# A change to a kernel

A Trainium2 kernel in raw Bass for eight cores. Each change is traced through the code before it is run; then its result is given, and at the end why.

## The inputs

From the reference program:

~~~python
kernel_name = 'mk_seq_preln_d2_jaxref_1024_8b3606'
~~~

The reference program's inputs, by name, type and shape, before any split over the cores:

~~~text
L0_attn_x: float32 [8, 2048, 1024]
L0_attn_Wq: float32 [1024, 1024]
L0_attn_bq: float32 [1024]
L0_attn_Wk: float32 [1024, 1024]
L0_attn_bk: float32 [1024]
L0_attn_Wv: float32 [1024, 1024]
L0_attn_bv: float32 [1024]
L0_attn_Wo: float32 [1024, 1024]
L0_attn_bo: float32 [1024]
L0_attn_decay_params: float32 [16, 2]
L0_attn_mix_weights: float32 [16, 2]
L0_ffn_weight: float32 [1024, 1024]
L0_ffn_bias: float32 [1024]
L1_attn_Wq: float32 [1024, 1024]
L1_attn_bq: float32 [1024]
L1_attn_Wk: float32 [1024, 1024]
L1_attn_bk: float32 [1024]
L1_attn_Wv: float32 [1024, 1024]
L1_attn_bv: float32 [1024]
L1_attn_Wo: float32 [1024, 1024]
L1_attn_bo: float32 [1024]
L1_attn_ln_gamma: float32 [1024]
L1_attn_ln_beta: float32 [1024]
L1_ffn_w_gate: float32 [2816, 1024]
L1_ffn_w_up: float32 [2816, 1024]
L1_ffn_w_down: float32 [1024, 2816]
~~~

## The kernel

This version passes the check below. Parts that the changes do not touch are left out, as marked.

~~~python
import numpy as np
import ml_dtypes
from contextlib import ExitStack
import concourse.bass as bass
import concourse.mybir as mybir
from concourse.bass_utils import run_bass_kernel_spmd
F32 = mybir.dt.float32
BF16 = mybir.dt.bfloat16
F16 = mybir.dt.float16
AF = mybir.ActivationFunctionType
ALU = mybir.AluOpType
AX = mybir.AxisListType
BFNP = ml_dtypes.bfloat16
T = 2048
D = 1024
NT = T // 128
NC = D // 128
NH = 16
NHP = 8
LNEPS = 1e-5
# ... lines 21 to 27 stand in the diff
WU_AT = DN2_AT + (NI - ND) * D * 2
class Space:
    def __init__(self, nc, prefix, at):
        self.nc, self.prefix, self.at = nc, prefix, at
    def __call__(self, name, shape, dtype):
        size = int(np.prod(shape[1:])) * mybir.dt.size(dtype)
        t = self.nc.alloc_sbuf_tensor_at(self.prefix + name, shape, dtype, offset=self.at)
        self.at += (size + 31) // 32 * 32
        assert self.at <= SB_END, (self.prefix + name, self.at)
        return t
class Tally:
    def __init__(self, nc, name):
        self.sem = nc.alloc_semaphore(name)
        self.n = 0
    def up(self):
        self.n += 1
        return 1
class Common:
    def __init__(self, nc):
        sp = Space(nc, "c_", SB_LOW)
# ... lines 48 to 66 stand in the diff
        self.w_loaded = nc.alloc_semaphore("ffn_weights_in")
        self.w_turned = nc.alloc_semaphore("ffn_weights_turned")
def layer_norm_stats(v, x, lst, c, bn, mean_var):
    for i in range(2):
        v.bn_stats(lst[:, c + 6 * i:c + 6 * i + 6], x[:, i * 512:(i + 1) * 512]).then_inc(bn.sem, bn.up())
# ... lines 72 to 76 left out
def block_scales(v, dv, xg, bm, nblk, qmax, eps):
    v.wait_ge(dv.sem, dv.n)
    v.tensor_reduce(bm[:, 0:nblk].unsqueeze(2), xg, AX.X, ALU.max,
                    apply_absolute_value=True).then_inc(dv.sem, dv.up())
# ... lines 81 to 88 left out
def quant_fp6(v, dv, x_ap, out_ap, scr, nblk, done, blk=32):
    W = nblk * blk
    bm, q = scr["bm"], scr["q8"]
# ... lines 92 to 102 left out
    v.tensor_tensor(qg, xg, rb, ALU.mult, saturate=False).then_inc(dv.sem, dv.up())
# ... lines 104 to 107 left out
class Prep:
    def __init__(self, nc, nm, at, jobs, slab, quant, blk):
        sb = Space(nc, nm, at)
        self.units = [(w, s, c, s0, ww) for w, s, nch, width, ww in jobs
                      for c in range(nch) for s0 in range(0, width, ww)]
# ... lines 113 to 115 left out
        self.scr["bm"] = sb("bm", [128, 3 * slab // blk], F32)
# ... lines 117 to 120 left out
        self.stored = [nc.alloc_semaphore(f"{nm}stored{i}") for i in range(2)]
    def load(self, sp, i):
        w, s, c, s0, ww = self.units[i]
        if i >= 2:
            sp.wait_ge(self.quantised, i - 1)
        sp.dma_start(out=self.wch[i % 2][:, 0:ww],
                     in_=w.ap()[c * 128:(c + 1) * 128, s0:s0 + ww]).then_inc(self.loaded[i % 2], 16)
    def sync_units(self, sp, a, b):
        if a == 0:
            self.load(sp, 0)
        for i in range(a, min(b, len(self.units))):
            if i + 1 < len(self.units):
                self.load(sp, i + 1)
            w, s, c, s0, ww = self.units[i]
            sp.wait_ge(self.quantised, i + 1)
            sp.dma_start(out=s.ap()[c * 128:(c + 1) * 128, s0:s0 + ww],
                         in_=self.wqb[i % 2][:, 0:ww]).then_inc(self.stored[i % 2], 16)
# ... lines 138 to 147 left out
    def sync_end(self, sp):
        n = len(self.units)
        sp.wait_ge(self.stored[0], 16 * ((n + 1) // 2))
        sp.wait_ge(self.stored[1], 16 * (n // 2))
class Prep4:
    def __init__(self, nc, nm, at, jobs):
        sb = Space(nc, nm, at)
        self.units = [(w, s, c, s0, ww) for w, s, nch, width, ww in jobs
                      for c in range(nch) for s0 in range(0, width, ww)]
# ... lines 157 to 159 left out
        self.bm = [sb(f"bm{i}", [128, 192], F32) for i in range(2)]
# ... lines 161 to 163 left out
        self.stored = [nc.alloc_semaphore(f"{nm}stored{i}") for i in range(4)]
        self.step = [nc.alloc_semaphore(f"{nm}lane_steps{i}") for i in range(2)]
        self.quantised = nc.alloc_semaphore(nm + "quantised")
    def load(self, sp, i):
        w, s, c, s0, ww = self.units[i]
        if i >= 4:
            sp.wait_ge(self.quantised, i - 3)
        sp.dma_start(out=self.wch[i % 4][:, 0:ww],
                     in_=w.ap()[c * 128:(c + 1) * 128, s0:s0 + ww]).then_inc(self.loaded[i % 4], 16)
    def sync_units(self, sp, turn, nturn, first):
        n = len(self.units)
        for i in range(3):
            self.load(sp, i)
        for i in range(n):
            if i + 3 < n:
                self.load(sp, i + 3)
            w, s, c, s0, ww = self.units[i]
            sp.wait_ge(self.quantised, i + 1)
            sp.dma_start(out=s.ap()[c * 128:(c + 1) * 128, s0:s0 + ww],
                         in_=self.wqb[i % 4][:, 0:ww]).then_inc(self.stored[i % 4], 16)
# ... lines 184 to 190 stand in the diff
            sp.wait_ge(self.stored[b], 16 * len(range(b, len(self.units), 4)))
    def lane(self, v, lane):
        for u in range(lane, len(self.units), 2):
            ww = self.units[u][4]
            nb, k, sem = ww // 16, 7 * (u // 2), self.step[lane]
            y, q, mag, bm, x = self.y[lane], self.q[lane], self.mag[lane], self.bm[lane], self.wch[u % 4]
# ... lines 197 to 201 left out
            v.tensor_reduce(bm[:, 0:nb].unsqueeze(2), xg, AX.X, ALU.max, apply_absolute_value=True).then_inc(sem, 1)
# ... lines 203 to 237 left out
def advance(steps, n):
    for _ in range(n):
        next(steps, None)
def build_fused():
    nc = bass.Bass("TRN2", target_bir_lowering=False)
    x0 = nc.dram_tensor("x", [T, D], F32, kind="ExternalInput")
    y = nc.dram_tensor("y", [T, D], F32, kind="ExternalOutput")
    x2 = nc.dram_tensor("xs2", [T, D], F32, kind="Internal")
    x3 = nc.dram_tensor("xs3", [T, D], F32, kind="Internal")
    def attn_dram(layer, pre):
# ... lines 248 to 254 stand in the diff
            d["gtab"] = nc.dram_tensor(pre + "gtab", [NH, NG], F16, kind="Internal")
        else:
# ... lines 257 to 259 left out
    dA = attn_dram(0, "a0_")
    f0_w = nc.dram_tensor("f0_w", [D, D], F32, kind="ExternalInput")
    f0_b = nc.dram_tensor("f0_b_row", [1, D], F32, kind="ExternalInput")
    f0_stg = nc.dram_tensor("f0_stg", [D, D], BF16, kind="Internal")
    dC = attn_dram(1, "a1_")
    f1_wg = nc.dram_tensor("f1_wg", [I_DIM, D], F32, kind="ExternalInput")
    f1_wu = nc.dram_tensor("f1_wu", [I_DIM, D], F32, kind="ExternalInput")
    f1_wd = nc.dram_tensor("f1_wd", [D, I_DIM], F32, kind="ExternalInput")
    stg_g = nc.dram_tensor("f1_stg_g", [I_DIM, D], BF16, kind="Internal")
    stg_u = nc.dram_tensor("f1_stg_u", [I_DIM, D], BF16, kind="Internal")
    stg_d = nc.dram_tensor("f1_stg_dn", [D, I_DIM], BF16, kind="Internal")
    cm = Common(nc)
    prep = Prep(nc, "p0_", cm.wo_at, [(f0_w, f0_stg, NC, D, D)], D, quant_fp6, 32)
    heads(nc, dv, "a0_", 0, cm, dA, x0, prep)
    rows0(nc, cm, dA, dC, x0, x2, f0_stg, f0_b)
    prep = Prep4(nc, "p1_", SB_END - 42 * 1024, [(f1_wd, stg_d, NC, I_DIM, 704), (f1_wg, stg_g, NI, D, D),
# ... lines 276 to 284 left out
def heads(nc, dv, pre, layer, cm, dram, x_d, prep):
    ctx = ExitStack()
    sb = Space(nc, pre, cm.rest)
    def ps(name, shape, dtype=F32):
        return ctx.enter_context(nc.psum_tensor(pre + name, shape, dtype))
    def sem(name):
        return nc.alloc_semaphore(pre + name)
# ... lines 292 to 313 stand in the diff
    psS = [ps("psS0", [128, 1024]), ps("psS1", [128, 1024])]
    pA, pB, pj = [ps("pA0", [128, 512]), ps("pA1", [128, 512])], ps("pB", [128, 512]), ps("pj", [128, 512])
    ptr = [pA[0].bitcast(BF16), pB.bitcast(BF16)]
    def pqk(i):
        return pA[1] if i < 8 and i % 2 else pj
    c_in = sem("consts_in")
# ... lines 320 to 328 stand in the diff
        vp, ve = sem("v_projected"), sem("v_copied")
        mk = sem("masked")
        dm_in, dist_in = sem("decays_in"), sem("dist_in")
        mix_v, mix_a = sem("mix_vector"), sem("mix_scalar")
# ... lines 333 to 344 stand in the diff
            if hp < 2 and layer == 1:
                continue
            if hp >= 2:
                g.wait_ge(qk, 8 * (hp - 1))
            for j, src in enumerate((dram["wqT"], dram["wkT"])):
# ... lines 350 to 359 stand in the diff
        for h2 in range(2):
            h = 2 * hp + h2
            sp.dma_start(out=emask[hp % 2][:, h2 * 4096:h2 * 4096 + 3968],
                         in_=bass.AP(dram["gtab"], h * NG, [[1, 128], [1, 3968]])).then_inc(em_in[hp % 2], 16)
    def sync_heads(sp):
        def load_x(t):
            if t >= 4:
                sp.wait_ge(u_s, t - 3)
            sp.dma_start(out=xt[t % 4], in_=x_d.ap()[t * 128:(t + 1) * 128, :]).then_inc(x_in[t % 4], 16)
        if layer == 0:
            load_x(0)
            sp.dma_start(out=eye[:], in_=cm.eye_d.ap()).then_inc(eye_in, 16)
# ... lines 372 to 381 stand in the diff
            sp.wait_ge(g_v, 4)
            sp.dma_start(out=dram["gtab"].ap(), in_=gtab).then_inc(tab_out, 16)
# ... lines 384 to 389 stand in the diff
                sp.dma_start(out=cm.wdT[1][:, n * D:(n + 1) * D], in_=prep.units[0][1].ap()[:, c * 128:(c + 1) * 128],
                             transpose=True).then_inc(cm.w_loaded, 16)
            prep.sync_units(sp, turn, NI - ND, 4 * NC)
            prep.sync_end(sp)
    def vector_heads(v):
# ... lines 395 to 407 left out
        def table(k):
            cw = min(1024, NG - 1024 * k)
            v.wait_ge(g_a, 2 * k + 2)
            v.tensor_tensor(gtab[:, 1024 * k:1024 * k + cw], gtmp[0][:, 0:cw], gtmp[1][:, 0:cw], ALU.add).then_inc(g_v, 1)
        def stats(t):
            v.wait_ge(x_in[t % 4], 16 * (t // 4 + 1))
            if t >= 2:
                v.wait_ge(u_s, t - 1)
            layer_norm_stats(v, xt[t % 4], lst, (t % 2) * 16, cm.bn, mv_s)
        def normalise(t):
            c0 = (t % 2) * 16
            v.wait_ge(rstd_s, t + 1)
            if t >= 2:
# ... lines 421 to 431 stand in the diff
            units = prep.vector_units(v, dv, 0, len(prep.units))
            stats(0)
            for t in range(NT):
# ... lines 435 to 458 stand in the diff
            if hp >= 2:
                v.wait_ge(sc, 64 * (hp - 1))
            v.tensor_scalar(qkb[j][hp % 2][:, ts * 512:(ts + 1) * 512], pqk(i)[:],
                            (bq, bk)[j][:, hp:hp + 1], None, ALU.add).then_inc(qe, 1)
        if layer == 0:
            for g in range(NSTEP):
                hp, qb, kc = g // 64, g // 16 % 4, g % 16
                if g % 64 == 0:
                    v.wait_ge(em_in[hp % 2], 32 * (hp // 2 + 1))
                c0 = (T - 1) + qb * 512 - kc * 128
                m3 = msk[g % NM][:].rearrange("p (h w) -> p h w", h=2)
                p3 = psS[g % 2][:].rearrange("p (h w) -> p h w", h=2)
                em = emask[hp % 2][:]
# ... lines 472 to 474 left out
                    v.wait_ge(ex, g - NM + 1)
                v.tensor_tensor(m3, p3, e3, ALU.mult).then_inc(mk, 1)
# ... lines 477 to 483 stand in the diff
            for h in range(64):
                advance(units, 2)
                if h % 2 == 0 and h >= 2:
                    weigh(h // 2 - 1)
                advance(units, 8)
                if h < 56:
                    qk_copy(8 + h)
            for _ in units:
                pass
        weigh(31)
    def scalar_heads(s):
# ... lines 495 to 501 left out
        def u_copy(t):
            s.wait_ge(tr, t + 1)
            s.activation(out=u_fm[:].rearrange("p (c w) -> p c w", c=NC)[:, :, t * 128:(t + 1) * 128],
                         in_=ptr[t % 2][:].rearrange("p (c w) -> p c w", c=NC), func=AF.Identity,
                         bias=np.float32(0.0)).then_inc(cp, 1)
        def qk_copy(i):
            hp, (j, ts) = i // 8, GROUPS[i % 8]
            s.wait_ge(qk, i + 1)
            if hp >= 2:
                s.wait_ge(sc, 64 * (hp - 1))
            s.activation(out=qkb[j][hp % 2][:, ts * 512:(ts + 1) * 512], in_=pqk(i)[:], func=AF.Identity,
                         bias=(bq, bk)[j][:, hp:hp + 1]).then_inc(qe, 1)
        def table(k):
            cw = min(1024, NG - 1024 * k)
            if k == 0:
                s.wait_ge(dist_in, 16)
            else:
                s.wait_ge(g_v, k)
# ... lines 520 to 532 stand in the diff
                    s.activation(out=dm[:, 2:4], in_=dm[:, 2:4], func=AF.Exp).then_inc(mix_a, 1)
                if t == 6:
                    s.wait_ge(mix_v, 6)
                    s.activation(out=dm[:, 2:4], in_=dm[:, 2:4], func=AF.Ln).then_inc(mix_a, 1)
# ... lines 537 to 543 stand in the diff
        def recip(b):
            s.wait_ge(pvd, 16 * (b + 1))
            s.activation(out=lsum[:], in_=pB[:], func=AF.Ln).then_inc(lnd, 1)
            s.wait_ge(lnd, b + 1)
            if b:
                s.wait_ge(at, b)
            s.activation(out=rec[:], in_=lsum[:], func=AF.Exp, scale=np.float32(-1.0)).then_inc(rc, 1)
        for g in range(NSTEP):
            if g >= NE:
                s.wait_ge(pvd, g - NE + 1)
            if layer == 0:
                s.wait_ge(mk, g + 1)
# ... lines 556 to 565 left out
    def tensor_heads(pe):
        def transposes(t):
            if t == 0:
                pe.wait_ge(eye_in, 16)
            pe.wait_ge(u_s, t + 1)
            if t >= 2:
                pe.wait_ge(cp, t - 1)
            for c in range(NC):
                inst = pe.transpose(ptr[t % 2][:, c * 128:(c + 1) * 128], ubf[t % 2][:, c * 128:(c + 1) * 128], eye[:])
            inst.then_inc(tr, 1)
        def v_project(t):
            if t == 0:
                pe.wait_ge(wv_in, 16)
            pe.wait_ge(cp, t + 1)
            if t >= 2:
                pe.wait_ge(ve, t - 1)
            for half in range(2):
                for c in range(NC):
                    inst = pe.matmul(psS[t % 2][:, half * 512:(half + 1) * 512],
                                     u_fm[:, c * T + t * 128:c * T + (t + 1) * 128],
                                     wv[:, c * D + half * 512:c * D + half * 512 + 512], start=(c == 0), stop=(c == NC - 1))
            inst.then_inc(vp, 1)
        def qk_project(i, c):
            hp, (j, ts) = i // 8, GROUPS[i % 8]
            if c == 0:
                if i % 8 == 0:
                    pe.wait_ge(w_in[hp % 2], 32 * (layer * NHP // 2 + hp // 2 + 1))
# ... lines 593 to 596 left out
            w0, u = j * D + c * 128, u_fm[:, c * T + ts * 512:c * T + (ts + 1) * 512]
            pe.matmul(pqk(i)[0:64, :], wqk[hp % 2][:, w0:w0 + 64], u, start=(c == 0), stop=(c == NC - 1),
                      tile_position=(0, 0))
            inst = pe.matmul(pqk(i)[64:128, :], wqk[hp % 2][:, w0 + 64:w0 + 128], u, start=(c == 0), stop=(c == NC - 1),
                             tile_position=(0, 64))
# ... lines 602 to 612 stand in the diff
            for c in range(NC):
                qk_project(i, c)
        scores_read = mk if layer == 0 else ex
        q_need = {0: 2, 4: 3, 8: 4, 12: 5, 16: 6, 32: 7, 48: 8}
        def scores(g):
            hp, qb, kc = g // 64, g // 16 % 4, g % 16
            qsl, ksl = slice(qb * 512, (qb + 1) * 512), slice(kc * 128, (kc + 1) * 128)
            q, k = qkb[0][hp % 2], qkb[1][hp % 2]
            if g % 64 in q_need:
                pe.wait_ge(qe, 8 * hp + q_need[g % 64])
# ... lines 623 to 627 left out
        def weighted(g):
            hp, b, kc = g // 64, g // 16, g % 16
            vb = kc * D + hp * 128
            e, first, last = ebf[g % NE], kc == 0, kc == NT - 1
# ... lines 632 to 657 left out
def rows0(nc, cm, dA, dC, x_d, y_d, stg, fb_d):
    ctx = ExitStack()
    sb = Space(nc, "r0_", cm.rest)
    def ps(name, shape, dtype=F32):
        return ctx.enter_context(nc.psum_tensor("r0_" + name, shape, dtype))
# ... lines 663 to 671 stand in the diff
    u32 = sb("u32", [128, D], F32)
    q8, bm = sb("q8", [128, D], FP8), sb("bm", [128, 3 * 32], F32)
    xqb, xqT = [sb(f"xqb{i}", [128, D], BF16) for i in range(2)], [sb(f"xqT{i}", [128, D], BF16) for i in range(2)]
    ub = [sb(f"ub{i}", [128, D], BF16) for i in range(3)]
# ... lines 676 to 683 stand in the diff
    fm, fa, mvb, rsb, ubs = sem("ffn"), sem("ffn_added"), sem("mean_var1"), sem("rstd1"), sem("u1")
    tu, cu, vm, vc = sem("u1_transposed"), sem("u1_copied"), sem("v_projected"), sem("v_copied")
    small = Tally(nc, "r0_scalar_steps")
    def sync_r0(sp):
        def load(t):
# ... lines 689 to 700 stand in the diff
                sp.wait_ge(ubs, t)
            sp.dma_start(out=y_d.ap()[t * 128:(t + 1) * 128, :], in_=xt[t % 4][:]).then_inc(st[t % 4], 16)
            if t + 3 < NT:
                load(t + 3)
# ... lines 705 to 713 stand in the diff
            for j, src in enumerate((dC["wqT"], dC["wkT"])):
# ... lines 715 to 720 stand in the diff
            q3 = q8[:].rearrange("p (n i) -> p n i", i=32)
            v.wait_ge(ua, t + 1)
            if t:
# ... lines 724 to 730 stand in the diff
            v.tensor_tensor(q3, u3, bm[:, 64:96].unsqueeze(2).broadcast_to([128, 32, 32]), ALU.mult,
                            saturate=False).then_inc(q.sem, q.up())
            v.wait_ge(q.sem, q.n)
            if t >= 2:
# ... lines 735 to 760 stand in the diff
    def scalar_r0(s):
        def rstd(lst, c, out):
            s.activation(out=lst[:, c:c + 1], in_=lst[:, c + 13:c + 14], func=AF.Ln, bias=cm.epsb[:, 0:1]).then_inc(small.sem, small.up())
            s.wait_ge(small.sem, small.n)
            s.activation(out=lst[:, c + 14:c + 15], in_=lst[:, c:c + 1], func=AF.Exp, scale=np.float32(-0.5)).then_inc(small.sem, small.up())
# ... lines 766 to 772 stand in the diff
                rstd(lsta, c, rsa)
                s.wait_ge(rsa, t + 1)
                if t:
# ... lines 776 to 782 stand in the diff
                             in_=pu[:].rearrange("p (c w) -> p c w", c=NC), func=AF.Copy).then_inc(cu, 1)
            if t < NT:
# ... lines 785 to 787 left out
                s.activation(out=xqT[t % 2][:], in_=pxq[:], func=AF.Copy).then_inc(cq, 1)
            if 1 <= t <= NT:
# ... lines 790 to 795 left out
                s.activation(out=ub[k % 3][:], in_=xt[k % 4][:], func=AF.Identity, scale=lstb[:, c + 14:c + 15],
                             bias=lstb[:, c + 15:c + 16]).then_inc(ubs, 1)
    def tensor_r0(pe):
        def out_project(t, fs):
# ... lines 800 to 812 stand in the diff
        out_project(0, 1)
        for t in range(NT + 2):
            if t + 1 < NT:
                out_project(t + 1, 0)
            if 2 <= t:
# ... lines 818 to 821 left out
                for c in range(NC):
                    inst = pe.transpose(pu[:, c * 128:(c + 1) * 128], ub[k % 3][:, c * 128:(c + 1) * 128], eye[:])
                inst.then_inc(tu, 1)
            if t < NT:
# ... lines 826 to 828 left out
                for c in range(NC):
                    inst = pe.transpose(pxq[:, c * 128:(c + 1) * 128], xqb[t % 2][:, c * 128:(c + 1) * 128], eye[:])
# ... lines 831 to 833 left out
            if 2 <= t:
                k = t - 2
                pe.wait_ge(cu, k + 1)
                if k == 0:
                    pe.wait_ge(wv_in, 16)
                else:
                    pe.wait_ge(vc, k)
                for fs in range(2):
                    for c in range(NC):
                        inst = pe.matmul(pv[:, fs * 512:(fs + 1) * 512], u_fm[:, c * T + k * 128:c * T + (k + 1) * 128],
                                         wv[:, c * D + fs * 512:c * D + (fs + 1) * 512], start=(c == 0), stop=(c == NC - 1))
                inst.then_inc(vm, 1)
# ... lines 846 to 860 stand in the diff
        block.gpsimd(gpsimd_r0)
        block.vector(vector_r0)
# ... lines 863 to 865 left out
def rows1(nc, cm, dram, x_d, y_d, stgs):
    ctx = ExitStack()
    sb = Space(nc, "r1_", SB_LOW + 8192 + NHP * T * 2 + NC * D * 2)
    def ps(name, shape, dtype=F32):
        return ctx.enter_context(nc.psum_tensor("r1_" + name, shape, dtype))
    def sem(name):
        return nc.alloc_semaphore("r1_" + name)
    NX, NS, NPT = 4, 4, 4
    attn, ones, wo, lst, eye = cm.attn, cm.ones, cm.wo[1], cm.lst, cm.eye
    gb = sb("gb", [128, 2 * D], F32)
    xt = [sb(f"xt{i}", [128, D], F32) for i in range(NX)]
    wrow = [sb(f"wrow{i}", [128, D], BF16) for i in range(NS)]
    yv = [sb(f"y{i}", [128, D], F32) for i in range(2)]
    lst2 = Space(nc, "r1_", SB_LOW + 7168)("lst2", [128, 2 * 16], F32)
    assert sb.at <= WG_AT
    wgT, wuT = (Space(nc, "f1_", at)(name, [128, NC * I_DIM], BF16) for at, name in ((WG_AT, "wgT"), (WU_AT, "wuT")))
# ... lines 882 to 888 stand in the diff
    def share(t):
        return range(min(3 * t, len(gates)), min(3 * t + 3, len(gates)))
# ... lines 891 to 897 stand in the diff
            if n >= NS:
                sp.wait_ge(turned, n - NS + 1)
            sp.dma_start(out=wrow[n % NS][:], in_=stg.ap()[r * 128:(r + 1) * 128, :]).then_inc(row_in[n % NS], 16)
        load(0)
        sp.dma_start(out=gb[:], in_=dram["gb"].ap().broadcast_to([128, 2 * D])).then_inc(gb_in, 16)
        for n in share(0):
            rows(n)
        for t in range(1, NX - 1):
            load(t)
        for t in range(NT):
            if t + NX - 1 < NT:
                load(t + NX - 1)
            for n in share(t + 1):
                rows(n)
# ... lines 912 to 918 stand in the diff
            g.wait_ge(us, t + 1)
            g.tensor_tensor(xt[t % NX][:], xt[t % NX][:], gb[:, D:2 * D], ALU.add).then_inc(xb, 1)
    def vector_r1(v):
        def finish(t):
# ... lines 923 to 926 left out
            v.scalar_tensor_tensor(out=xt[t % NX][:], in0=yv[t % 2][:], scalar=lst2[:, c + 14:c + 15], in1=xt[t % NX][:],
                                   op0=ALU.mult, op1=ALU.add).then_inc(xo, 1)
        v.wait_ge(gb_in, 16)
        for t in range(NT):
# ... lines 931 to 933 left out
            v.tensor_add(yv[t % 2][:], po[t % 2][:], yv[t % 2][:]).then_inc(ya, 1)
            v.wait_ge(ya, t + 1)
            if t >= 2:
                v.wait_ge(xo, t - 1)
# ... lines 938 to 941 left out
            v.scalar_tensor_tensor(out=yv[t % 2][:], in0=yv[t % 2][:], scalar=lst2[:, c + 12:c + 13], in1=gb[:, 0:D],
                                   op0=ALU.subtract, op1=ALU.mult).then_inc(zs, 1)
        finish(NT - 1)
# ... lines 945 to 951 stand in the diff
                         bias=lst[:, c + 15:c + 16]).then_inc(us, 1)
        def weight_copy(n):
            w, stg, r = gates[n]
            s.wait_ge(turned, n + 1)
            s.activation(out=w[:].rearrange("p (c i) -> p c i", c=NC)[:, :, r * 128:(r + 1) * 128],
                         in_=ptr[n % NPT][:].rearrange("p (c i) -> p c i", c=NC), func=AF.Copy).then_inc(cm.w_turned, 1)
        u(0)
        for t in range(NT):
            c = (t % 2) * 16
            s.wait_ge(mv, t + 1)
            s.activation(out=lst2[:, c + 15:c + 16], in_=lst2[:, c + 13:c + 14], func=AF.Ln, bias=cm.epsb[:, 0:1]).then_inc(ln, 1)
            s.wait_ge(ln, t + 1)
            s.activation(out=lst2[:, c + 14:c + 15], in_=lst2[:, c + 15:c + 16], func=AF.Exp, scale=np.float32(-0.5)).then_inc(rs, 1)
# ... lines 965 to 968 left out
    def tensor_r1(pe):
        def transposes(n):
            pe.wait_ge(row_in[n % NS], 16 * (n // NS + 1))
            if n >= NPT:
                pe.wait_ge(cm.w_turned, n - NPT + 1)
            for c in range(NC):
# ... lines 975 to 980 stand in the diff
                    transposes(n)
            if t >= 2:
                pe.wait_ge(ya, t - 1)
            for fs in range(2):
                fsl = slice(fs * 512, (fs + 1) * 512)
# ... lines 986 to 992 stand in the diff
                transposes(n)
    with nc.Block() as block:
# ... lines 995 to 1019 left out
def ffn1(nc, cm, x_d, y_d, stg_d, weights):
    ctx = ExitStack()
    sb = Space(nc, "f1_", SB_LOW + 8192)
    def ps(name, shape, dtype=F32):
        return ctx.enter_context(nc.psum_tensor("f1_" + name, shape, dtype))
    def sem(name):
        return nc.alloc_semaphore("f1_" + name)
    NQ = 8
# ... lines 1028 to 1030 left out
    xt = [sb(f"xt{i}", [128, D], F32) for i in range(3)]
# ... lines 1032 to 1036 left out
    bm = [sb(f"bm{i}", [128, 96], F32) for i in range(4)]
    qb = [sb(f"qb{i}", [128, 512], BF16) for i in range(NQ)]
    xqT = [sb(f"xqT{i}", [128, D], BF16) for i in range(2)]
# ... lines 1040 to 1044 left out
    x_in, st = [sem(f"x_in{i}") for i in range(3)], [sem(f"stored{i}") for i in range(3)]
# ... lines 1046 to 1052 left out
    pieces, at, group = ffn1_order()
    def width(p):
        return 512 if p[0] == "x" else ISL[p[2]][1] - ISL[p[2]][0]
    def load(sp, t):
        if t >= 3:
            sp.wait_ge(st[t % 3], 16 * (t // 3))
        sp.dma_start(out=xt[t % 3][:], in_=x_d.ap()[t * 128:(t + 1) * 128, :]).then_inc(x_in[t % 3], 16)
# ... lines 1060 to 1266 left out
    def tensor_f1(pe):
        def transposes(p):
            e, n = group[p], at[p]
            pe.wait_ge(qs, n + 1)
            if e >= 2:
                pe.wait_ge(ev, e - 1)
            for c in range(width(p) // 128):
                inst = pe.transpose(ptr[e % 2][:, c * 128:(c + 1) * 128], qb[n % NQ][:, c * 128:(c + 1) * 128], eye[:])
            inst.then_inc(tr, 1)
        def gate_up(m):
# ... lines 1277 to 1288 left out
            for c in range(NC):
                inst = pe.matmul(pu[m % 2][:, 0:i1 - i0], xqT[t % 2][:, c * 128:(c + 1) * 128],
                                 wuT[:, c * I_DIM + i0:c * I_DIM + i1], start=(c == 0), stop=(c == NC - 1))
            inst.then_inc(um, 1)
        def down(m):
# ... lines 1294 to 1300 left out
            for ic in range(i0 // 128, i1 // 128):
                wd, w0 = (cm.wdT[0], ic * D) if ic < ND else (cm.wdT[1], (ic - ND) * D)
                for fs in range(2):
                    inst = pe.matmul(pd[:, fs * 512:(fs + 1) * 512], hqT[m % 3][:, ic * 128 - i0:ic * 128 - i0 + 128],
# ... lines 1305 to 1328 left out
def _attn_host_inputs(Wq, bq, Wk, bk, Wv, bv, Wo, bo):
    d = {}
    d["wqT"] = np.ascontiguousarray(Wq.T)
    d["wkT"] = np.ascontiguousarray(Wk.T)
    d["wvT"] = np.ascontiguousarray(Wv.T)
# ... lines 1334 to 1340 stand in the diff
def _get_prog(name, builder):
    if name not in _progs:
# ... lines 1343 to 1379 left out
~~~

## The check

Each version is built for the chip and then run in the instruction-level simulator with its race detector on. The run must end, and the outputs must be finite and agree with the reference within bounds. A version can fail by a data race, a semaphore race, a deadlock, NaN or inf, wrong values, a read of memory that it has not written, or a refusal by the build. The simulator fills memory that was never written with NaN and refuses most reads of bytes that still belong to an earlier tile.

## Change 1, to the kernel above

~~~diff
--- before.py
+++ after.py
@@ -21,7 +21,7 @@
 NI = 22
 I_DIM = 2816
 SB_LOW, SB_END = 16512, 229344
-ND = 11
+ND = 12
 DN_AT = SB_END - (NI * D + 2 * NC * I_DIM) * 2
 WG_AT = DN_AT + ND * D * 2
 DN2_AT = WG_AT + NC * I_DIM * 2
@@ -48,19 +48,24 @@
         self.eye, self.ones = sp("eye", [128, 128], BF16), sp("ones", [128, 128], BF16)
         self.epsb = sp("epsb", [128, 1], F32)
         self.lst = sp("lst", [128, NT * 16], F32)
-        self.bo = [sp(f"bo{i}", [1, D], BF16) for i in range(2)]
+        self.bo = sp("bo", [1, D], BF16)
         sp.at = SB_LOW + 8192
         self.attn = sp("attn", [128, NHP * T], BF16)
         self.u_fm = sp("u_fm", [128, NC * T], BF16)
         self.v_all = sp("v_all", [128, NT * D], BF16)
         self.wqk = [sp(f"wqk{i}", [128, 2 * D], BF16) for i in range(2)]
         self.rest = sp.at
+        self.wf = Space(nc, "c_", self.rest)("wf", [128, NC * D], BF16)
+        self.wf_in = nc.alloc_semaphore("first_ffn_weight_in")
+        self.bo_in = nc.alloc_semaphore("bo_row_in")
         self.wo_at = SB_END - NC * D * 2
         self.wo = [Space(nc, "c_", self.wo_at)("wo0", [128, NC * D], BF16), self.u_fm[:, 0:NC * D]]
         self.dist = nc.inline_tensor(np.abs(np.arange(NG, dtype=np.float32) - (T - 1)).reshape(1, NG), name="dist")
         self.eye_d = nc.inline_tensor(np.eye(128, dtype=BFNP), name="eye_bf")
         self.qk_in = [nc.alloc_semaphore(f"qk_weights_in{i}") for i in range(2)]
         self.bn = Tally(nc, "half_statistics")
+        self.x_in = [nc.alloc_semaphore(f"x_in{i}") for i in range(4)]
+        self.x_st = [nc.alloc_semaphore(f"x_stored{i}") for i in range(4)]
         self.wdT = [Space(nc, "c_", DN_AT)("wd0", [128, ND * D], BF16),
                     Space(nc, "c_", DN2_AT)("wd1", [128, (NI - ND) * D], BF16)]
         self.wo_in = [nc.alloc_semaphore(f"wo_in{i}") for i in range(2)]
@@ -184,7 +189,7 @@
             if first + 4 <= i < first + 4 + nturn:
                 if i == first + 4:
                     for b in range(4):
-                        sp.wait_ge(self.stored[b], 16 * len(range(b, first, 4)))
+                        sp.wait_ge(self.stored[b], 16 * len(range(b, i + 1, 4)))
                 turn(sp, i - first - 4)
     def sync_end(self, sp):
         for b in range(4):
@@ -248,7 +253,7 @@
         d = {}
         for nm, shape in (("wqT", [D, D]), ("wkT", [D, D]), ("wvT", [D, D]),
                           ("woT", [D, D]), ("bq_pc", [128, NC]), ("bk_pc", [128, NC]),
-                          ("bv_row", [1, D]), ("bo_row", [1, D])):
+                          ("bv_pc", [128, NC]), ("bo_row", [1, D])):
             d[nm] = nc.dram_tensor(pre + nm, shape, F32, kind="ExternalInput")
         if layer == 0:
             d["dpmix"] = nc.dram_tensor(pre + "dpmix", [NH, 4], F32, kind="ExternalInput")
@@ -292,22 +297,22 @@
     LAG = 3 if layer == 0 else 2
     NE, NM = LAG + 2, 3
     attn, u_fm, v_all, wqk, eye, ones, epsb = cm.attn, cm.u_fm, cm.v_all, cm.wqk, cm.eye, cm.ones, cm.epsb
-    bq, bk = sb("bq", [128, NC], F32), sb("bk", [128, NC], F32)
+    if layer == 0:
+        emask = [sb(f"emask{i}", [128, 2 * 4096], F16) for i in range(2)]
+    bq, bk, bv = [sb(n, [128, NC], F32) for n in ("bq", "bk", "bv")]
     qkb = [[sb(f"{n}b{i}", [128, T], BF16) for i in range(2)] for n in "qk"]
     ebf = [sb(f"ebf{i}", [128, 1024], BF16) for i in range(NE)]
     if layer == 1:
         assert sb.at + 2 * 512 * 4 <= DN2_AT
-    lsum, rec = sb("lsum", [128, 512], F32), sb("rec", [128, 512], F32)
+    lsum, rec, mean = [sb(n, [128, 512], F32) for n in ("lsum", "rec", "mean")]
     if layer == 0:
         lst = sb("lst", [128, 2 * 16], F32)
         msk = [sb(f"msk{i}", [128, 1024], F32) for i in range(NM)]
-        emask = [sb(f"emask{i}", [128, 2 * 4096], F16) for i in range(2)]
         dm = sb("dm", [16, 8], F32)
         dist, gtmp = emask[1].bitcast(F32)[0:16, 0:NG], [msk[n][0:16, :] for n in range(2)]
         gtab = emask[0][0:16, 0:NG]
         a32 = attn.bitcast(F32)
         xt = [a32[:, i * D:(i + 1) * D] for i in range(2)] + [qkb[j][1].bitcast(F32)[:, 0:D] for j in range(2)]
-        bvb = a32[:, 2 * D:3 * D]
         ubf = [attn[:, 6 * D + i * D:7 * D + i * D] for i in range(2)]
         wv = attn[:, 8 * D:16 * D]
         assert sb.at <= cm.wo_at
@@ -320,9 +325,9 @@
     w_in = cm.qk_in
     qk, qe = sem("qk_projected"), sem("qk_copied")
     sc, ex, pvd = sem("scores"), sem("exps"), sem("pv_done")
-    lnd, rc, at = sem("sums_log"), sem("recip"), sem("attn_written")
+    lnd, rc, at, biased = sem("sums_log"), sem("recip"), sem("attn_weighted"), sem("attn_biased")
     if layer == 0:
-        bv_in, wv_in, c_one, eye_in = sem("bv_in"), sem("wv_in"), sem("ones_set"), sem("eye_in")
+        wv_in, c_one, eye_in = sem("wv_in"), sem("ones_set"), sem("eye_in")
         x_in = [sem(f"x_in{i}") for i in range(4)]
         mv_s, ln_s, rstd_s, u_s = sem("mean_var"), sem("ln_var"), sem("rstd"), sem("u_written")
         tr, cp = sem("transposed"), sem("u_fm_copied")
@@ -333,12 +338,23 @@
         g_a, g_v, tab_out = sem("decay_exp"), sem("decay_summed"), sem("decays_out")
         em_in = [sem(f"emask_in{i}") for i in range(2)]
     def gpsimd_heads(g):
+        def bias(b):
+            if b == 0:
+                g.wait_ge(c_in, 48)
+            g.wait_ge(at, b + 1)
+            g.tensor_scalar(attn[:, (b // 4) * T + (b % 4) * 512:(b // 4) * T + (b % 4 + 1) * 512], mean[:],
+                            bv[:, b // 4:b // 4 + 1], None, ALU.add).then_inc(biased, 1)
         if layer == 0:
             g.dma_start(out=wv.rearrange("p (c f) -> p c f", c=NC),
                         in_=dram["wvT"].ap().rearrange("(c p) f -> p c f", p=128)).then_inc(wv_in, 16)
         for hp in range(NHP):
+            if hp == 0 and layer == 0:
+                g.wait_ge(u_s, 2)
+            if hp == 1 and layer == 0:
+                prep.sync_units(g, 0, len(prep.units))
+            for b in range(max(4 * hp - 12, 0), max(4 * hp - 8, 0)):
+                bias(b)
             if hp == 2 and layer == 0:
-                prep.sync_units(g, 0, len(prep.units))
                 prep.sync_end(g)
                 g.dma_start(out=cm.wo[0][:].rearrange("p (c f) -> p c f", c=NC),
                             in_=dram["woT"].ap().rearrange("(c p) f -> p c f", p=128)).then_inc(cm.wo_in[0], 16)
@@ -350,10 +366,14 @@
                 g.dma_start(out=wqk[hp % 2][:, j * D:(j + 1) * D].rearrange("p (c f) -> p c f", c=NC),
                             in_=src.ap().rearrange("(c p) f -> p c f", p=128)
                             [:, :, hp * 128:(hp + 1) * 128]).then_inc(w_in[hp % 2], 16)
+        for b in range(20, 27):
+            bias(b)
         if layer == 1:
             g.wait_ge(qk, 8 * NHP)
             g.dma_start(out=cm.wo[1].rearrange("p (c f) -> p c f", c=NC),
                         in_=dram["woT"].ap().rearrange("(c p) f -> p c f", p=128)).then_inc(cm.wo_in[1], 16)
+        for b in range(27, 32):
+            bias(b)
     def load_emask(sp, hp):
         if hp >= 2:
             sp.wait_ge(mk, 64 * (hp - 1))
@@ -372,10 +392,10 @@
             for t in range(1, 4):
                 load_x(t)
             sp.dma_start(out=dm[:, 0:4], in_=dram["dpmix"].ap()).then_inc(dm_in, 16)
-            sp.dma_start(out=bvb, in_=dram["bv_row"].ap().broadcast_to([128, D])).then_inc(bv_in, 16)
             sp.dma_start(out=dist, in_=cm.dist.ap().broadcast_to([16, NG])).then_inc(dist_in, 16)
         sp.dma_start(out=bq[:], in_=dram["bq_pc"].ap()).then_inc(c_in, 16)
         sp.dma_start(out=bk[:], in_=dram["bk_pc"].ap()).then_inc(c_in, 16)
+        sp.dma_start(out=bv[:], in_=dram["bv_pc"].ap()).then_inc(c_in, 16)
         if layer == 0:
             for t in range(4, NT):
                 load_x(t)
@@ -384,6 +404,11 @@
             sp.wait_ge(tab_out, 16)
             for hp in range(NHP):
                 load_emask(sp, hp)
+            prep.sync_end(sp)
+            sp.wait_ge(mk, 64 * (NHP - 1))
+            for c in range(NC):
+                sp.dma_start(out=cm.wf[:, c * D:(c + 1) * D], in_=prep.units[0][1].ap()[:, c * 128:(c + 1) * 128],
+                             transpose=True).then_inc(cm.wf_in, 16)
         else:
             def turn(sp, n):
                 c = ND + n
@@ -421,11 +446,6 @@
                 v.wait_ge(tr, t - 1)
             v.tensor_scalar(ubf[t % 2], xt[t % 4], lst[:, c0 + 12:c0 + 13], lst[:, c0 + 14:c0 + 15],
                             ALU.subtract, ALU.mult).then_inc(u_s, 1)
-        def v_copy(t):
-            if t == 0:
-                v.wait_ge(bv_in, 16)
-            v.wait_ge(vp, t + 1)
-            v.tensor_tensor(v_all[:, t * D:(t + 1) * D], psS[t % 2][:], bvb, ALU.add).then_inc(ve, 1)
         if layer == 0:
             v.memset(epsb[:], LNEPS).then_inc(c_one, 1)
             v.memset(ones[:], 1.0).then_inc(c_one, 1)
@@ -435,24 +455,21 @@
                 if t + 1 < NT:
                     stats(t + 1)
                 normalise(t)
-                if t >= 2:
-                    v_copy(t - 2)
                 if t == 4:
                     decays()
                 if t == 5:
                     mix()
-                if 7 <= t < 11:
-                    table(t - 7)
-                if t >= 3:
-                    advance(units, 6)
-            v_copy(NT - 2)
-            v_copy(NT - 1)
+                if 8 <= t < 12:
+                    table(t - 8)
+                if t >= 4:
+                    advance(units, 4)
             for _ in units:
                 pass
         def weigh(b):
             v.wait_ge(rc, b + 1)
-            v.tensor_mul(attn[:, (b // 4) * T + (b % 4) * 512:(b // 4) * T + (b % 4 + 1) * 512],
-                         pA[b % 2][:], rec[:]).then_inc(at, 1)
+            if b:
+                v.wait_ge(biased, b)
+            v.tensor_mul(mean[:], pA[b % 2][:], rec[:]).then_inc(at, 1)
         def qk_copy(i):
             hp, (j, ts) = i // 8, GROUPS[i % 8]
             v.wait_ge(qk, i + 1)
@@ -477,7 +494,7 @@
                 if kc == 4 and g >= 16:
                     weigh(g // 16 - 1)
         else:
-            v.wait_ge(c_in, 32)
+            v.wait_ge(c_in, 48)
             for i in range(8):
                 qk_copy(i)
             units = prep.vector_units(v)
@@ -520,13 +537,20 @@
             for n in range(2):
                 s.activation(out=gtmp[n][:, 0:cw], in_=dist[:, 1024 * k:1024 * k + cw], func=AF.Exp, scale=dm[:, n:n + 1],
                              bias=dm[:, 2 + n:3 + n]).then_inc(g_a, 1)
+        def v_copy(t):
+            s.wait_ge(vp, t + 1)
+            s.activation(out=v_all[:, t * D:(t + 1) * D], in_=psS[t % 2][:], func=AF.Identity,
+                         bias=np.float32(0.0)).then_inc(ve, 1)
         if layer == 0:
             s.wait_ge(c_one, 1)
             rstd(0)
-            for t in range(NT):
+            for t in range(NT + 4):
                 if t + 1 < NT:
                     rstd(t + 1)
-                u_copy(t)
+                if t < NT:
+                    u_copy(t)
+                if t >= 4:
+                    v_copy(t - 4)
                 if t == 4:
                     s.wait_ge(mix_v, 3)
                     s.activation(out=dm[:, 0:2], in_=dm[:, 0:2], func=AF.Ln).then_inc(mix_a, 1)
@@ -537,7 +561,7 @@
                     s.wait_ge(mix_a, 3)
                 if 7 <= t < 11:
                     table(t - 7)
-        s.wait_ge(c_in, 32)
+        s.wait_ge(c_in, 48)
         if layer == 0:
             for i in range(8):
                 qk_copy(i)
@@ -602,11 +626,11 @@
             if c == NC - 1:
                 inst.then_inc(qk, 1)
         if layer == 0:
-            transposes(0)
-            for t in range(NT):
-                if t + 1 < NT:
-                    transposes(t + 1)
-                v_project(t)
+            for t in range(NT + 3):
+                if t < NT:
+                    transposes(t)
+                if t >= 3:
+                    v_project(t - 3)
             pe.wait_ge(ve, NT)
             pe.wait_ge(c_one, 2)
         for i in range(8):
@@ -663,9 +687,9 @@
     def sem(name):
         return nc.alloc_semaphore("r0_" + name)
     attn, u_fm, v_all, eye, ones, wo = cm.attn, cm.u_fm, cm.v_all, cm.eye, cm.ones, cm.wo[0]
-    wf, wv = sb("wf", [128, NC * D], BF16), sb("wv", [128, NC * D], BF16)
-    bvb = sb("bvb", [128, D], F32)
-    fbr = sb("fbr", [1, D], BF16)
+    sb.at += 2 * NC * D
+    wf, wv = cm.wf, sb("wv", [128, NC * D], BF16)
+    bob, fbb, qeps = sb("bob", [128, D], F32), sb("fbb", [128, D], F32), sb("qeps", [128, 32], F32)
     lsta = sb("lsta", [128, 2 * 16], F32)
     lstb = cm.lst
     xt = [sb(f"xt{i}", [128, D], F32) for i in range(4)]
@@ -676,8 +700,9 @@
     assert sb.at <= cm.wo_at
     po, pf, pv = ps("po", [128, 1024]), ps("pf", [128, 1024]), ps("pv", [128, 1024])
     pxq, pu = ps("pxq", [128, 1024], BF16), ps("pu", [128, 1024], BF16)
-    wf_in, wv_in, row_in, bv_in = sem("wf_in"), sem("wv_in"), sem("rows_in"), sem("bv_in")
-    x_in, st = [sem(f"x_in{i}") for i in range(4)], [sem(f"stored{i}") for i in range(4)]
+    wv_in, bo_in, fb_in, qe_set = sem("wv_in"), sem("bo_in"), sem("fb_in"), sem("quant_floor_set")
+    xo, xf = sem("x_out_bias"), sem("x_ffn_bias")
+    x_in, st = cm.x_in, cm.x_st
     om, oa, mva, rsa, ua = sem("projected"), sem("added"), sem("mean_var"), sem("rstd"), sem("u")
     q, tq, cq = Tally(nc, "r0_quant"), sem("xq_transposed"), sem("xq_copied")
     xq = sem("quantised")
@@ -689,12 +714,11 @@
             if t >= 4:
                 sp.wait_ge(st[t % 4], 16 * (t // 4))
             sp.dma_start(out=xt[t % 4][:], in_=x_d.ap()[t * 128:(t + 1) * 128, :]).then_inc(x_in[t % 4], 16)
-        for t in range(3):
-            load(t)
-        for c in range(NC):
-            sp.dma_start(out=wf[:, c * D:(c + 1) * D], in_=stg.ap()[:, c * 128:(c + 1) * 128],
-                         transpose=True).then_inc(wf_in, 16)
-        sp.dma_start(out=bvb[:], in_=dC["bv_row"].ap().broadcast_to([128, D])).then_inc(bv_in, 16)
+        load(0)
+        sp.dma_start(out=bob[:], in_=dA["bo_row"].ap().broadcast_to([128, D])).then_inc(bo_in, 16)
+        load(1)
+        sp.dma_start(out=fbb[:], in_=fb_d.ap().broadcast_to([128, D])).then_inc(fb_in, 16)
+        load(2)
         for t in range(NT):
             sp.wait_ge(fa, t + 1)
             if t >= 1:
@@ -705,9 +729,12 @@
         for i in range(4):
             sp.wait_ge(st[i], 16 * (NT // 4))
     def gpsimd_r0(g):
-        g.dma_start(out=cm.bo[0][:], in_=dA["bo_row"].ap()).then_inc(row_in, 16)
-        g.dma_start(out=fbr[:], in_=fb_d.ap()).then_inc(row_in, 16)
-        g.dma_start(out=cm.bo[1][:], in_=dC["bo_row"].ap()).then_inc(row_in, 16)
+        def out_bias(t):
+            g.wait_ge(x_in[t % 4], 16 * (t // 4 + 1))
+            g.tensor_tensor(xt[t % 4][:], xt[t % 4][:], bob[:], ALU.add).then_inc(xo, 1)
+        def ffn_bias(t):
+            g.wait_ge(ua, t + 1)
+            g.tensor_tensor(xt[t % 4][:], xt[t % 4][:], fbb[:], ALU.add).then_inc(xf, 1)
         g.dma_start(out=wv[:].rearrange("p (c f) -> p c f", c=NC),
                     in_=dC["wvT"].ap().rearrange("(c p) f -> p c f", p=128)).then_inc(wv_in, 16)
         for hp in range(2):
@@ -715,6 +742,15 @@
                 g.dma_start(out=cm.wqk[hp][:, j * D:(j + 1) * D].rearrange("p (c f) -> p c f", c=NC),
                             in_=src.ap().rearrange("(c p) f -> p c f", p=128)
                             [:, :, hp * 128:(hp + 1) * 128]).then_inc(cm.qk_in[hp], 16)
+        g.dma_start(out=cm.bo[:], in_=dC["bo_row"].ap()).then_inc(cm.bo_in, 16)
+        g.wait_ge(bo_in, 16)
+        out_bias(0)
+        out_bias(1)
+        g.wait_ge(fb_in, 16)
+        for t in range(NT):
+            ffn_bias(t)
+            if t + 2 < NT:
+                out_bias(t + 2)
     def vector_r0(v):
         def quant(t):
             u3 = u32[:].rearrange("p (n i) -> p n i", i=32)
@@ -724,7 +760,8 @@
                 v.wait_ge(xq, t)
             v.tensor_reduce(bm[:, 0:32].unsqueeze(2), u3, AX.X, ALU.max, apply_absolute_value=True).then_inc(q.sem, q.up())
             v.wait_ge(q.sem, q.n)
-            v.tensor_scalar(bm[:, 32:64], bm[:, 0:32], 2.0 ** 6 / 7.5, 2.0 ** 6 * 1e-30, ALU.mult, ALU.max).then_inc(q.sem, q.up())
+            v.scalar_tensor_tensor(out=bm[:, 32:64], in0=bm[:, 0:32], scalar=2.0 ** 6 / 7.5, in1=qeps[:],
+                                   op0=ALU.mult, op1=ALU.max).then_inc(q.sem, q.up())
             v.wait_ge(q.sem, q.n)
             v.reciprocal(bm[:, 64:96], bm[:, 32:64]).then_inc(q.sem, q.up())
             v.wait_ge(q.sem, q.n)
@@ -735,26 +772,23 @@
                 v.wait_ge(tq, t - 1)
             v.tensor_tensor(xqb[t % 2][:].rearrange("p (n i) -> p n i", i=32), q3,
                             bm[:, 32:64].unsqueeze(2).broadcast_to([128, 32, 32]), ALU.mult).then_inc(xq, 1)
-        for t in range(NT + 3):
+        v.memset(qeps[:], 2.0 ** 6 * 1e-30).then_inc(qe_set, 1)
+        v.wait_ge(qe_set, 1)
+        for t in range(NT + 1):
             if t < NT:
-                v.wait_ge(x_in[t % 4], 16 * (t // 4 + 1))
+                v.wait_ge(xo, t + 1)
                 v.wait_ge(om, t + 1)
                 v.tensor_add(xt[t % 4][:], po[:], xt[t % 4][:]).then_inc(oa, 1)
                 v.wait_ge(oa, t + 1)
                 if t >= 2:
                     v.wait_ge(ua, t - 1)
                 layer_norm_stats(v, xt[t % 4], lsta, (t % 2) * 16, cm.bn, mva)
-            if 3 <= t:
-                v.wait_ge(vm, t - 2)
-                if t == 3:
-                    v.wait_ge(bv_in, 16)
-                v.tensor_tensor(v_all[:, (t - 3) * D:(t - 2) * D], pv[:], bvb[:], ALU.add).then_inc(vc, 1)
             if t < NT:
                 quant(t)
             if 1 <= t <= NT:
                 k = t - 1
                 v.wait_ge(fm, k + 1)
-                v.wait_ge(ua, k + 1)
+                v.wait_ge(xf, k + 1)
                 v.tensor_add(xt[k % 4][:], pf[:], xt[k % 4][:]).then_inc(fa, 1)
                 v.wait_ge(fa, k + 1)
                 layer_norm_stats(v, xt[k % 4], lstb, k * 16, cm.bn, mvb)
@@ -766,7 +800,7 @@
             s.activation(out=lst[:, c + 1:c + 2], in_=lst[:, c + 12:c + 13], func=AF.Copy, scale=np.float32(-1.0)).then_inc(small.sem, small.up())
             s.wait_ge(small.sem, small.n)
             s.activation(out=lst[:, c + 15:c + 16], in_=lst[:, c + 1:c + 2], func=AF.Copy, scale=lst[:, c + 14:c + 15]).then_inc(out, 1)
-        for t in range(NT + 2):
+        for t in range(NT + 3):
             if t < NT:
                 c = (t % 2) * 16
                 s.wait_ge(mva, t + 1)
@@ -776,7 +810,11 @@
                     s.wait_ge(xq, t)
                 s.activation(out=u32[:], in_=xt[t % 4][:], func=AF.Identity, scale=lsta[:, c + 14:c + 15],
                              bias=lsta[:, c + 15:c + 16]).then_inc(ua, 1)
-            if 2 <= t:
+            if 3 <= t:
+                k = t - 3
+                s.wait_ge(vm, k + 1)
+                s.activation(out=v_all[:, k * D:(k + 1) * D], in_=pv[:], func=AF.Copy).then_inc(vc, 1)
+            if 2 <= t < NT + 2:
                 k = t - 2
                 s.wait_ge(tu, k + 1)
                 s.activation(out=u_fm[:].rearrange("p (c w) -> p c w", c=NC)[:, :, k * 128:(k + 1) * 128],
@@ -800,13 +838,11 @@
             fsl = slice(fs * 512, (fs + 1) * 512)
             if t == 0 and fs == 0:
                 pe.wait_ge(cm.wo_in[0], 16)
-                pe.wait_ge(row_in, 48)
             if t and fs == 0:
                 pe.wait_ge(oa, t)
             for g in range(NHP):
-                pe.matmul(po[:, fsl], attn[:, g * T + t * 128:g * T + (t + 1) * 128],
-                          wo[:, g * D + fs * 512:g * D + (fs + 1) * 512], start=(g == 0), stop=False)
-            inst = pe.matmul(po[:, fsl], ones[0:1, :], cm.bo[0][0:1, fsl], start=False, stop=True)
+                inst = pe.matmul(po[:, fsl], attn[:, g * T + t * 128:g * T + (t + 1) * 128],
+                                 wo[:, g * D + fs * 512:g * D + (fs + 1) * 512], start=(g == 0), stop=(g == NHP - 1))
             if fs:
                 inst.then_inc(om, 1)
         out_project(0, 0)
@@ -846,15 +882,14 @@
             if t < NT:
                 pe.wait_ge(cq, t + 1)
                 if t == 0:
-                    pe.wait_ge(wf_in, 16 * NC)
+                    pe.wait_ge(cm.wf_in, 16 * NC)
                 else:
                     pe.wait_ge(fa, t)
                 for fs in range(2):
                     fsl = slice(fs * 512, (fs + 1) * 512)
                     for c in range(NC):
-                        pe.matmul(pf[:, fsl], xqT[t % 2][:, c * 128:(c + 1) * 128],
-                                  wf[:, c * D + fs * 512:c * D + (fs + 1) * 512], start=(c == 0), stop=False)
-                    inst = pe.matmul(pf[:, fsl], ones[0:1, :], fbr[0:1, fsl], start=False, stop=True)
+                        inst = pe.matmul(pf[:, fsl], xqT[t % 2][:, c * 128:(c + 1) * 128],
+                                         wf[:, c * D + fs * 512:c * D + (fs + 1) * 512], start=(c == 0), stop=(c == NC - 1))
                 inst.then_inc(fm, 1)
     with nc.Block() as block:
         block.sync(sync_r0)
@@ -882,7 +917,7 @@
     po = [ps(f"po{i}", [128, 1024]) for i in range(2)]
     ptr = [ps(f"ptr{i}", [128, 1024], BF16) for i in range(NPT)]
     gb_in, row_in, turned = sem("gamma_beta_in"), [sem(f"weight_rows_in{i}") for i in range(NS)], sem("weights_transposed")
-    x_in, st = [sem(f"x_in{i}") for i in range(NX)], [sem(f"stored{i}") for i in range(NX)]
+    x_in, st, past = cm.x_in, cm.x_st, NT // 4
     om, us, ya, mv, ln, rs, zs, xb, xo = (sem("projected"), sem("u"), sem("y"), sem("mean_var"),
                                           sem("ln_var"), sem("rstd"), sem("z"), sem("x_beta"), sem("x_next"))
     gates = [(w, stg, r) for r in range(NI) for w, stg in ((wgT, stgs[0]), (wuT, stgs[1]))]
@@ -891,7 +926,7 @@
     def sync_r1(sp):
         def load(t):
             if t >= NX:
-                sp.wait_ge(st[t % NX], 16 * (t // NX))
+                sp.wait_ge(st[t % NX], 16 * (past + t // NX))
             sp.dma_start(out=xt[t % NX][:], in_=x_d.ap()[t * 128:(t + 1) * 128, :]).then_inc(x_in[t % NX], 16)
         def rows(n):
             w, stg, r = gates[n]
@@ -912,7 +947,7 @@
             sp.wait_ge(xo, t + 1)
             sp.dma_start(out=y_d.ap()[t * 128:(t + 1) * 128, :], in_=xt[t % NX][:]).then_inc(st[t % NX], 16)
         for i in range(NX):
-            sp.wait_ge(st[i], 16 * len(range(i, NT, NX)))
+            sp.wait_ge(st[i], 16 * (past + NT // NX))
     def gpsimd_r1(g):
         g.wait_ge(gb_in, 16)
         for t in range(NT):
@@ -945,7 +980,7 @@
     def scalar_r1(s):
         def u(t):
             c = t * 16
-            s.wait_ge(x_in[t % NX], 16 * (t // NX + 1))
+            s.wait_ge(x_in[t % NX], 16 * (past + t // NX + 1))
             if t >= 2:
                 s.wait_ge(xo, t - 1)
             s.activation(out=yv[t % 2][:], in_=xt[t % NX][:], func=AF.Identity, scale=lst[:, c + 14:c + 15],
@@ -975,6 +1010,7 @@
                 inst = pe.transpose(ptr[n % NPT][:, c * 128:(c + 1) * 128], wrow[n % NS][:, c * 128:(c + 1) * 128], eye[:])
             inst.then_inc(turned, 1)
         pe.wait_ge(cm.wo_in[1], 16)
+        pe.wait_ge(cm.bo_in, 16)
         for t in range(NT):
             if t >= 2:
                 for n in share(t - 2):
@@ -986,7 +1022,7 @@
                 for g in range(NHP):
                     pe.matmul(po[t % 2][:, fsl], attn[:, g * T + t * 128:g * T + (t + 1) * 128],
                               wo[:, g * D + fs * 512:g * D + (fs + 1) * 512], start=(g == 0), stop=False)
-                inst = pe.matmul(po[t % 2][:, fsl], ones[0:1, :], cm.bo[1][0:1, fsl], start=False, stop=True)
+                inst = pe.matmul(po[t % 2][:, fsl], ones[0:1, :], cm.bo[0:1, fsl], start=False, stop=True)
             inst.then_inc(om, 1)
         for t in range(NT - 2, NT):
             for n in share(t):
@@ -1334,7 +1370,7 @@
     d["woT"] = np.ascontiguousarray(Wo.T)
     d["bq_pc"] = np.ascontiguousarray(bq.reshape(NC, 128).T)
     d["bk_pc"] = np.ascontiguousarray(bk.reshape(NC, 128).T)
-    d["bv_row"] = np.ascontiguousarray(bv.reshape(1, D))
+    d["bv_pc"] = np.ascontiguousarray(bv.reshape(NC, 128).T)
     d["bo_row"] = np.ascontiguousarray(bo.reshape(1, D))
     return d
 _progs = {}
~~~

### Trace

1. The hunks in order.
- ND goes 11→12, moving WG_AT and DN2_AT.
- Common: one `bo`; `wf` at `rest`; `wf_in`, `bo_in`; shared `x_in`/`x_st`.
- Prep4 waits for stores through unit i.
- `bv_row` becomes `bv_pc`.
- heads: emask first in space, new `bv` and `mean`, GpSimd `bias(b)`, semaphore `biased`, prep moved to hp 1, `wf` loaded late by SP.
- heads: `v_copy` moves from Vector to Scalar; PE and Scalar loops lengthen; `c_in` 48; vector tables shift to t=8..11.
- rows0: biases added on GpSimd (`bob`, `fbb`, `xo`, `xf`), `qeps`, `v_copy` on Scalar, bias matmuls dropped.
- rows1: `past` counts, `bo_in` wait. Host: `bv_pc`.

2. Addresses. DN_AT = 229344−135168 = 94176; WG_AT = 118752; DN2_AT = 163808; WU_AT = 184288, whose 45056 bytes end at 229344 exactly. `rest` = 24704+3·32768+8192 = 131200.
- heads 0: emask to 163968, three biases 164064, qkb 180448, ebf 190688, lsum/rec/mean 196832, lst 196960, msk 209248, dm 209280, under wo_at 212960.
- heads 1: qkb to 147680, ebf 155872 (the assert needs 159968 ≤ 163808), three scratch rows to 162016, still below wdT[1] at 163808. wdT[1] ends at 184288, below Prep4's 186336.
- rows0: wv 147584..163968, through ub 208640, under 212960. rows1 ends at 114816 ≤ 118752.

All fit.

3. Does `wf` (131200..147584) overwrite live bytes? It is exactly emask[0]. `sp.wait_ge(mk, 64 * (NHP - 1))` is 448, so steps 0..447 are done: hp 6, the last user of emask[0], is finished, and hp 7 reads emask[1]. The `gtab` alias was closed by `tab_out`. Source f0_stg: `prep.sync_end(sp)` waits 64 on each `stored`, eight units over two slots, so the data has landed as the Trainium skill's DMA page requires of a full count. In rows0, `sb.at += 2 * NC * D` skips 16384 bytes, precisely `wf`, and PE waits `cm.wf_in` 128. All the transposes come from SP alone.

4. Layer-0 projection pipeline: can Scalar and PE lock?
- PE iteration t runs `transposes(t)` (cp ≥ t−1) and `v_project(t-3)` (cp ≥ t−2, ve ≥ t−4).
- Scalar iteration s runs `u_copy(s)` (tr s+1), then `v_copy(s-4)` (vp s−3, from PE iteration s−1). That PE iteration needs ve s−5, produced in Scalar iteration s−2.
- Last: PE t=18 projects tile 15; Scalar t=19 copies it; ve = 16 satisfies `pe.wait_ge(ve, NT)`.

psS[t%2] is freed by ve before reuse, and PE's wait covers reads of v_all. No cycle.

5. Tables. Scalar runs table(0) in iteration 7, after rstd(8). Vector iteration 8 runs normalise(8) with rstd_s 9 available, then table(0) with g_a 2. Scalar iteration 8 needs u_s 9 through tr 9, given before Vector's table, and then g_v 1. Scalar iteration 10 needs g_v 3 from Vector iteration 10, whose g_a 6 came from Scalar iteration 9. Prep units advance from t=4; GpSimd needs only u_s 2 to reach `sync_units`. This closes.

6. `bias` coverage: ranges for hp 3..7 give 0..19, then 20..26 and 27..31, so all 32. `mean`: Vector waits `biased` b before writing; GpSimd waits `at` b+1 before reading. `at` still marks pA and rec as read. The operands are SBUF only (fp32 in, bf16 out, fp32 [128,1] scalar), so GpSimd's lack of PSUM access is respected. `bv` has `c_in` 48, three DMAs. The attn aliases (xt, ubf, wv) were last read before `pvd`, which precedes rc and `at`.

7. Could GpSimd's weight loads and biases deadlock?
- Before loading weights for hp it needs `at` 4·hp−8, reached at Vector step 64·hp−124, then `qk` 8(hp−1). In the layer-1 schedule projection i=8+h belongs to the eight steps from 8h, so this is met by about step 64·hp−128. Those weights are needed at 64·hp−64. For hp=4: bias 7 at step 132, weights needed at 192.
- Layer 1 waits `qk` 64 between bias 26 and 27. Projection 63 falls at h=55; `weigh(28)`, which needs biased 28, is at h=58.
- The layer-0 interleaving on PE is in lines left out.

Printed counts show no cycle.

8. Does adding bv after normalisation alter the result? The weights divided by their sum total one, and `bv.reshape(NC,128).T` puts feature hp·128+p at partition p, column hp, matching `vb = kc*D + hp*128`. The value is the same.

9. Prep4: at i=36 the wait is 160 on slot 0 and 144 on the others, exactly the stores issued so far, the newest just above. No later store can fill the count. Turns cover i=36..45, ten columns 12..21.

10. rows0 biases. `out_bias(t)` waits x_in and increments xo; Vector waits xo t+1 and om. `ffn_bias(t)` waits ua t+1, so Scalar and the statistics have read xt; Vector then waits xf k+1.
- First: Vector 0 needs out_bias(0); Vector 1 needs xo 2, xf 1 (ua 1).
- Vector 3 needs xo 4: GpSimd iteration 1, load(3), issued after fa 1 from Vector 1.
- Middle: xf t+1 needs out_bias(t+1), hence load(t+1), issued after fa t−1 from Vector t−1.
- Last: ffn_bias(15) after ua 16, with no further out_bias.

Slot reload remains behind st and ubs. bob and fbb are waited on before use.

11. rows0 `v_copy`: Scalar t copies k=t−3 after vm t−2 from PE t−1; PE t then needs vc t−2 and cu t−1, both from Scalar t. PE 17 gets vc 15 from Scalar 17; Scalar 18 copies 15. Scalar writes u32(t) before that wait, so quant(t) is not held. `qeps` is set by memset and waited on; (x·s) max floor is unchanged. The matmul groups now stop at their last real matmul.

12. Shared semaphores: rows0 makes four loads and stores per slot, 64. rows1 waits 16(4+t//4+1) for loads, 16(4+t//4) for stores, ending at 128. `cm.bo` is waited for through `bo_in`. Semaphores removed outnumber those added.

13. No fault follows. The riskiest access is the `wf` transpose into emask[0] during heads, closed by `sp.wait_ge(mk, 64 * (NHP - 1))`. Remaining doubt lies in left-out ffn1 lines that use ND. The forecast is a pass.

Verdict before the run: it passes the check (chance of passing: 86 in 100).

### Result

The version passed the check. It also gave the right result on a Trainium2 chip.

## Why change 1 passed

A near version failed with a data race:

~~~text
RaceCondition: Single-core race (core 0)
WRITE(c_wd1_56) without proper synchronization with prior op READ(a1_mean_12274) which is Pool instruction #131, but this WRITE is only synchronized with Pool instructions through #130. The current op is SDMA packets on HWDGE queue of SP (qSPDynamicHW) engines 0,1,2,3,4,5,6,7,8,9,10,11,12,13,14,15 (#161 on engine 0).
[cut]
~~~

From that version to this one:

~~~diff
--- before.py
+++ after.py
@@ -22,5 +22,5 @@
 I_DIM = 2816
 SB_LOW, SB_END = 16512, 229344
-ND = 11
+ND = 12
 DN_AT = SB_END - (NI * D + 2 * NC * I_DIM) * 2
 WG_AT = DN_AT + ND * D * 2
~~~

The change adds a third scratch row, `mean`, to the heads. In layer 1, GpSimd's `bias(b)` reads it while SP's `turn` fills `cm.wdT[1]` by transposing DMA.

From `rest` = 131200, three biases, `qkb` and four `ebf` tiles end at 155872. `lsum` and `rec` end at 159968, and `mean` fills 159968 to 162016. The line `ND = 12` puts DN2_AT at 163808, 1792 bytes above `mean`, so no ordering between the two is needed.

With `ND = 11`, the only line that differs, DN2_AT is 161760. The last 256 bytes of `mean` (64 of its 512 fp32 columns) then coincide with the first 256 bytes of `wd1`, which the first turn writes. The message names this pair: WRITE(c_wd1_56) against READ(a1_mean_12274) by Pool. SP's waits before `turn` count `quantised` and `stored`, never `biased` directly. The message shows the write ordered only after Pool instructions through #130, so the read at #131 is not ordered.

The assert `sb.at + 2 * 512 * 4 <= DN2_AT` counts two rows, not three. It compares 159968 and holds for either ND, so it could not catch this.

The kernel before the change had no `mean`; its scratch ended at 159936, below 161760. The rule, that overlapping bytes need an order, comes from the message; the addresses come from the code.

The trace in hindsight. Step 2 decided the near version's risk: it carried "three scratch rows to 162016" past the assert's 159968 and compared the sum with 163808, which recounts correctly. It did not remark that the assert omits the third row. Step 13 named the `wf` transpose as the riskiest access instead, though that place is also properly closed in step 3.



Step 7 rested on left-out PE interleaving in layer 0, and step 13 left a doubt about unseen ffn1 lines that use ND. The pass settles both for the simulator, and the correct result on the chip supports it.

To carry over. When a change adds a scratch tile beneath a buffer placed at a fixed address, add up the end of every tile and compare it with that address; an assert that hard-codes the old number of tiles does not cover the new one.
